# A change to a kernel

A Trainium2 kernel in raw Bass. Each change is traced through the code before it is run; then its result is given, and at the end why.

## The inputs

From the reference program:

~~~python
kernel_name = 'mk_flamingo_gated_d1_seqx_r4_b667d5'
~~~

The reference program's inputs, by name, type and shape:

~~~text
x: float32 [4, 512, 256]
ctx_1024: float32 [4, 1601, 256]
itok_BxS_0_511: int32 [4, 512]
g_xattn: float32 [1]
g_ffn: float32 [1]
L0_xattn_Wq: float32 [256, 256]
L0_xattn_Wkv: float32 [512, 256]
L0_xattn_Wo: float32 [256, 256]
L0_ffn_gate_w: float32 [8, 256]
L0_ffn_w1: float32 [8, 256, 1024]
L0_ffn_b1: float32 [8, 1024]
L0_ffn_w2: float32 [8, 1024, 256]
L0_ffn_b2: float32 [8, 256]
~~~

## The kernel

This version passes the check below. Parts that the changes do not touch are left out, as marked.

~~~python
from contextlib import ExitStack, nullcontext
import concourse.bass as bass
from concourse import mybir
P = 128
F32 = mybir.dt.float32
F16 = mybir.dt.float16
BF16 = mybir.dt.bfloat16
I32 = mybir.dt.int32
U8 = mybir.dt.uint8
U32 = mybir.dt.uint32
ALU = mybir.AluOpType
ACT = mybir.ActivationFunctionType
AX_X = mybir.AxisListType.X
HEADS, WIN, TOP_K = 16, 4, 2
EPS = 1e-5
MASKED = -3.0e38
X_SCALE, W_SCALE, H_SCALE = 64.0, 64.0, 4.0
W_UNSCALE = 1.0 / (H_SCALE * W_SCALE) / W_SCALE
def flamingo_layer(nc, x, ctx_in, seg, g_xattn, g_ffn, Wq, Wkv, Wo, gate_w, w1, b1, w2, b2, out):
    B, S, D = x.shape
    CTX = ctx_in.shape[1]
    E, _, F = w1.shape
    T = B * S // P
    TPB = S // P
    HD = D // HEADS
    KC = D // P
    FC = F // P
    NT = T * TOP_K + E - 1
    FULL = T * TOP_K
    N_TOK = B * S
    CHUNKS = CTX // P
    CTX_ROWS = CTX + WIN - 1
    SLOTS, HOME = 8, 4
    LATE = T - 4
    SEEN = T - 5
    UNITS = 4 * E
    UC = KC * F // 2
    assert TPB == 4 and KC == 2 and FC == 8 and T == 16 and UNITS == 2 * T and D == 256
    XD = D + E
    b2_split = nc.dram_tensor("b2_split", (2, E, D), F16).ap()
    xd = nc.dram_tensor("tokens_split", (N_TOK, XD), F32).ap()
    kv_near = [nc.dram_tensor(f"near_rows_{b}", (P, 2 * D), F32).ap() for b in range(B)]
    kv_all = nc.dram_tensor("all_rows", (B * CTX_ROWS, 2 * D), F32).ap()
# ... lines 44 to 53 left out
    with ExitStack() as ctx:
        def sb(name, shape, dt):
            return ctx.enter_context(nc.sbuf_tensor(name, shape, dt))
        def sem(name):
            return ctx.enter_context(nc.semaphore(name))
# ... lines 59 to 61 left out
        WT = sb("WT", [P, 2, KC, D], F32)
# ... lines 63 to 139 left out
        def over(i, *dims, spare=spare):
            names = " ".join("abc"[:len(dims)])
            n = 1
            for d in dims:
                n *= d
            return spare[:, i:i + n].rearrange(f"p ({names}) -> p {names}", **dict(zip("abc", dims)))
# ... lines 146 to 192 left out
        tile_e = over(1860, NT).bitcast(I32)
        tile_p = over(1900, NT).bitcast(I32)
# ... lines 195 to 205 left out
        ps = ctx.enter_context(nc.psum_tensor("ps", [P, 8, 512], F32))
# ... lines 207 to 240 left out
        def wait(eng, name, value):
            if not isinstance(value, int) or value > 0:
                eng.wait_ge(s[name], value)
        def slot(u):
            c = u % SLOTS
            if c < HOME:
                return sel[:, c, :, :]
            spot = 16 + 2 * (c - HOME)
            return w_parts[:, spot:spot + 2, :, :].rearrange("p u a c -> p (u a c)").bitcast(F32)\
                .rearrange("p (j c) -> p j c", j=WIN)
        def tiles_in(t, *lags):
            return [0 <= t + lag < T for lag in lags]
        def expert_steps(step, lead, lag):
            for q in range(-lead, NT + lag):
                step(q, q % 4, lambda d: 0 <= q + d < NT)
        def turned_at(u):
            return ps_x2T[:, 0:256] if u < LATE else ps[:, 2 * (u % 2), 0:256]
        def logits_at(u):
            return ps_logit[:, 0:E] if u < LATE or u % 2 else ps[:, 1, 0:E]
        def x2T_at(u):
            return x2T[:, :, :] if u < LATE else late_x2T[:, u % 2, :, :]
        def split_at(u):
            return xsplit[:, u % 3, :] if u < T - 3 else late_split[:, u - T + 3, :]
        def norm_call(u):
            return u // 2 if u < LATE else u - LATE // 2
        def inverse(some):
            return r_rs[:, some].rearrange("p (t o) -> p t o", o=1).to_broadcast([P, some.stop - some.start, E])
        def tile_count(eng):
            return eng.value_load(tiles_i[0:1, 0:1], min_val=FULL, max_val=NT)
        def filled(eng, tiles, q):
            return eng.If(tiles > q) if q >= FULL else nullcontext()
        def turned(eng, q):
            if q == 0:
                eng.wait_ge(s["xT_ok"], 1)
            else:
                eng.wait_ge(s[f"xT_in{q % 2}"], (q + 1) // 2 * 16)
        def at(v):
            return slice(v, v + 1) if isinstance(v, int) else bass.ds(v, 1)
        def spread_mid(ap, n):
            return ap.rearrange("p (o c) -> p o c", o=1).to_broadcast([P, n, ap.shape[1]])
        def place(v):
            return w_parts[:, at(v), :, :].rearrange("p u a c -> p (u a c)").bitcast(F32)
        def part(v, a):
            return w_parts[:, at(v), a, :].rearrange("p u c -> p (u c)")
        def unit_places(eng, places, u):
            rank, j = u // 4, u % 4
            if j == 0:
                places[:] = [eng.value_load(order_i[0:1, r:r + 1], min_val=1, max_val=E) if r else 0
                             for r in (rank, rank + 1)]
            before_, own = places
            return own * 4 + (j - 2), before_ * 4 + j if j < 2 else own * 4 + (j - 4)
        def flag(eng):
            eng.wait_ge(s["seg_flag"], 1)
            return eng.value_load(general_i[0:1, 0:1], min_val=0, max_val=1)
        def weights_in(eng, t):
            e, k = t // 2, t % 2
            rows = (w1_rows, w2_rows)[k]
            n = (D, F)[k]
            dst = w_parts[:, 2 * t + 2:2 * t + 4, :, :].rearrange("p u a c -> p (u a c)").bitcast(F32)\
                .rearrange("p (k n) -> p k n", k=n // P)
            eng.dma_start(dst, rows[e * n:e * n + n, :].rearrange("(k p) n -> p k n", p=P)).then_inc(s[f"w_in{k}"], 16)
        @block.sync
        def _(sp):
# ... lines 304 to 308 left out
            def tokens_in(b):
                sp.dma_start(xs[:, TPB * b:TPB * b + TPB, :], x_v[:, TPB * b:TPB * b + TPB, :]).then_inc(s[f"x_in{b}"], 16)
            sp.wait_ge(s["wkv_in"], 16)
            tokens_in(2)
            def chunk(n, done, src, dst):
                sp.dma_start(ctx_g, ctx_rows[bass.ds(src, P), :]).then_inc(s["g_ctx"], 16)
                sp.wait_ge(s["g_kv"], n + 1)
                sp.dma_start(kv_all[bass.ds(dst, P), :], kv_g).then_inc(s["g_stored"], 16)
                wait(sp, "g_stored", done * 16 + 16)
                sp.sem_inc(s["unused"], 1)
# ... lines 319 to 367 left out
            sp.dma_start(b2_rows[0:2, :], b2_split.rearrange("i e n -> i (e n)")).then_inc(s["b2_rows_in"], 16)
            sp.wait_ge(s["rt"], RT_LIST)
            tiles = tile_count(sp)
            def tokens_turned(q):
                with filled(sp, tiles, q):
                    sp.wait_ge(s[f"gathered{q % 4}"], 16 * (q // 4 + 1))
                    wait(sp, "h_ps", q * 2 - 2)
                    sp.dma_start(xT[q % 2], xg16[q % 4], transpose=True).then_inc(s[f"xT_in{q % 2}"], 16)
# ... lines 376 to 380 left out
            sp.wait_ge(s["out_in"], 16 * T)
            wait(sp, "scattered", tiles * 16)
            sp.sem_inc(s["unused"], 1)
        @block.gpsimd
        def _(pool):
# ... lines 386 to 403 left out
            pool.affine_select(out=far_ahead[:, :], in_=far_ahead[:, :], compare_op=ALU.not_equal, fill=4096.0, base=0,
                               pattern=[[-1, P]], channel_multiplier=1).then_inc(s["consts"], 1)
            def first_norms(n, some):
                pool.wait_ge(s["aggr1"], some.stop)
                pool.tensor_scalar(rstd1[:, some], mv1[:, some, 1], EPS, None, ALU.add).then_inc(s["var1"], 1)
                pool.wait_ge(s["var1"], 2 * n - 1)
                pool.tensor_tensor(rstd1[:, some], rstd1[:, some], half[:, some], ALU.pow).then_inc(s["rstd1_ok"], 1)
                pool.wait_ge(s["rstd1_ok"], n)
                pool.tensor_tensor(shift1[:, some], mv1[:, some, 0], rstd1[:, some], ALU.mult).then_inc(s["var1"], 1)
                pool.wait_ge(s["var1"], 2 * n)
                pool.tensor_scalar(shift1[:, some], shift1[:, some], -1.0, None, ALU.mult).then_inc(s["shift1_ok"], 1)
            first_norms(1, slice(0, TPB))
            pool.wait_ge(s["win_ok"], 1)
# ... lines 417 to 419 left out
            def values(u):
                pool.wait_ge(s["prob_ok"], u + 1)
                v = slot(u)[:, :, D:2 * D].rearrange("p j (h d) -> p j h d", d=HD)
                pr = prob[:, u % 2, :, :].rearrange("p j (h o) -> p j h o", o=1).to_broadcast([P, WIN, HEADS, HD])
                pool.tensor_tensor(v, v, pr, ALU.mult).then_inc(s["v_ok"], 1)
            def norms(u, n):
# ... lines 426 to 430 left out
                pool.wait_ge(s["var2_ok"], i + 1)
                pool.tensor_tensor(rstd2[:, some], var2[:, 0:n], half[:, 0:n], ALU.pow).then_inc(s["rstd2_ok"], 1)
                if u == T - 1:
                    return
# ... lines 435 to 438 left out
                last.then_inc(s["shift2_ok"], 1)
            def gather(first, last):
                with pool.If(general < 1):
                    for u in range(first, last):
# ... lines 443 to 454 left out
            def remainder(u):
                pool.wait_ge(s["x2hi_ok"], u + 1)
                pool.tensor_tensor(split_at(u)[:, D:2 * D], x2[:, u % 2, :], split_at(u)[:, 0:D], ALU.subtract)\
                    .then_inc(s["xsplit_ok"], 1)
            def shifts(some, found):
                pool.wait_ge(s["rt"], found)
                first = r_m8[:, some, 0:1].to_broadcast([P, some.stop - some.start, E])
                pool.tensor_tensor(r_tmp[:, some, :], logit[:, some, :], first, ALU.subtract).then_inc(s["shifts_ok"], 1)
            gather(0, TPB)
            first_norms(2, slice(TPB, T))
# ... lines 465 to 468 left out
            for t in range(T - 1):
                if t >= 1:
                    values(t - 1)
                if t >= 4 and t % 2 == 0:
                    norms(t - 4, 2)
                if 0 < t < 3:
# ... lines 475 to 494 left out
            pool.wait_ge(s["rt_exp"], 2)
            pool.wait_ge(s["rt"], RT_CUM)
            late = slice(SEEN, T)
            pool.tensor_scalar(r_p[:, late, :], r_ex[:, late, :], gate2[:, 0:1], None, ALU.mult).then_inc(s["comb_ok"], 1)
            pool.wait_ge(s["comb_ok"], 1)
            pool.tensor_tensor(r_p[:, late, :], r_p[:, late, :], r_m16[:, late, :], ALU.mult).then_inc(s["comb_ok"], 1)
            pool.wait_ge(s["rt"], RT_INVERSE)
            pool.wait_ge(s["comb_ok"], 2)
            pool.tensor_tensor(r_comb[:, late, :], r_p[:, late, :], inverse(late), ALU.mult).then_inc(s["comb_ok"], 1)
# ... lines 504 to 507 left out
            pool.wait_ge(s["comb_in"], 32)
            pool.wait_ge(s["rt"], RT_SLOT)
            tiles = []
            def moe(q, k, live):
                if live(1):
                    if q == -1:
                        pool.wait_ge(s["rt"], RT_LIST)
                        tiles.append(tile_count(pool))
                    with filled(pool, tiles[0] if tiles else None, q + 1):
                        e = pool.value_load(tile_e[0:1, at(q + 1)], min_val=0, max_val=E - 1)
                        turned(pool, q + 1)
                        pool.tensor_tensor(slot_w[:, at(q + 1)], xg[(k + 1) % 4][:, bass.ds(e + D, 1)], valid[:, at(q + 1)],
                                           ALU.mult).then_inc(s["slot_w_ok"], 1)
                if live(4):
                    with filled(pool, tiles[0] if tiles else None, q + 4):
                        wait(pool, "slot_w_ok", q + 1)
                        pool.indirect_dma_start(xg[k], None, xd, bass.IndirectOffsetOnAxis(slot_row[:, at(q + 4)], 0))\
                            .then_inc(s[f"gathered{k}"], 16)
                if live(-1):
                    if q == 1:
                        pool.wait_ge(s["out_in"], 16 * T)
                    with filled(pool, tiles[0] if tiles else None, q - 1):
                        wait(pool, "scattered", q * 16 - 16)
                        pool.wait_ge(s["y_ok"], q)
                        pool.indirect_dma_start(out_rows, bass.IndirectOffsetOnAxis(slot_row[:, at(q - 1)], 0),
                                                y_sb[(k + 3) % 4], None, compute_op=ALU.add).then_inc(s["scattered"], 16)
            expert_steps(moe, 4, 1)
            wait(pool, "scattered", tiles[0] * 16)
            pool.sem_inc(s["unused"], 1)
        @block.scalar
        def _(act):
# ... lines 539 to 554 left out
            def chunk(n):
                act.wait_ge(s["g_ctxT_ps"], n + 1)
                act.activation(ctxT_g.rearrange("p k c -> p (k c)"), ps[:, 6, 0:256], ACT.Copy).then_inc(s["g_ctxT"], 1)
                act.wait_ge(s["g_kv_ps"], n + 1)
                act.activation(kv_g, ps[:, 5, :], ACT.Copy).then_inc(s["g_kv"], 1)
            with act.If(general > 0):
                with act.Fori(0, B * (CHUNKS + 1)) as n:
                    chunk(n)
            def keys_values(b):
                act.wait_ge(s["kv_ps"], b + 1)
                act.activation(kv_sb[:, b, :], kv_bank[b], ACT.Copy).then_inc(s["kv_ok"], 1)
            keys_values(0)
            def first_x(u):
                act.wait_ge(s["shift1_ok"], 1 if u < TPB else 2)
                wait(act, "xnT_ps", u - 1)
                act.activation(xn[:, u % 2, :], xs[:, u, :], ACT.Identity, scale=rstd1[:, u:u + 1],
                               bias=shift1[:, u:u + 1]).then_inc(s["xn_ok"], 1)
            def first_turned(u):
                act.wait_ge(s["xnT_ps"], u + 1)
                wait(act, "q_ps", u)
                act.activation(xnT[:, :, :].rearrange("p k c -> p (k c)"), ps_t[:, 0:256], ACT.Copy)\
                    .then_inc(s["xnT_ok"], 1)
            def exponentials(t):
                act.wait_ge(s["shifted"], t + 1)
                act.activation(weight[t % 2].rearrange("p j h -> p (j h)"),
                               score[t % 2].rearrange("p j h -> p (j h)"), ACT.Exp,
                               scale=float(HD) ** -0.5).then_inc(s["exped"], 1)
            def attended(u):
                act.wait_ge(s["aT_ps"], u + 1)
                wait(act, "o_ps", u)
                act.activation(aT[:, :, :].rearrange("p k c -> p (k c)"), ps_a[:, 0:256], ACT.Copy)\
                    .then_inc(s["aT_ok"], 1)
            def second_x(u):
                n, c = u % 2, u % 4
                act.wait_ge(s["shift2_ok"], norm_call(u) + 1)
                wait(act, "x2T_ps", u - 1)
                wait(act, "xsplit_ok", u - 1)
                act.activation(x2[:, n, :], xs[:, u, :], ACT.Identity, scale=rstd2[:, c:c + 1],
                               bias=shift2[:, c:c + 1]).then_inc(s["x2_ok"], 1)
            def first_half(u):
                if u < T - 1:
                    act.wait_ge(s["x2_ok"], u + 1)
                else:
                    act.wait_ge(s["x2_last"], 1)
                if u < T - 3:
                    wait(act, f"xd_out{u % 3}", 16 * (u // 3))
                act.activation(split_at(u)[:, 0:D], x2[:, u % 2, :], ACT.Copy).then_inc(s["x2hi_ok"], 1)
            def token_out(u):
                act.wait_ge(s["xsplit_ok"], u + 1)
                act.dma_start(xd_v[u][:, 0:D], split_at(u).bitcast(F32)).then_inc(s[f"xd_out{u % 3}"], 16)
            def second_turned(u):
                act.wait_ge(s["x2T_ps"], u + 1)
                wait(act, "logit_ps", u if u < LATE else u - 1)
                act.activation(x2T_at(u).rearrange("p k c -> p (k c)"), turned_at(u), ACT.Copy).then_inc(s["x2T_ok"], 1)
            def logits_kept(u):
                act.wait_ge(s["logit_ps"], u + 1)
                act.activation(logit[:, u, :], logits_at(u), ACT.Copy, scale=1.0 / X_SCALE).then_inc(s["logit_ok"], 1)
            def exponentials_of(some, n):
                act.wait_ge(s["shifts_ok"], n)
                act.activation(r_ex[:, some, :], r_tmp[:, some, :], ACT.Exp).then_inc(s["rt_exp"], 1)
            first_x(0)
            act.wait_ge(s["wT_ps"], 1)
# ... lines 617 to 633 left out
            act.activation(gateT[:, :, :].rearrange("p k c -> p (k c)"), ps[:, 3, 0:KC * E], ACT.Copy)\
                .then_inc(s["small_T"], 1)
            act.activation(b1T[:, :], ps[:, 3, 64:64 + E * FC], ACT.Copy).then_inc(s["small_T"], 1)
            act.wait_ge(s["small_in"], 64)
            act.activation(tanh_g[:, :], gates[:, :], ACT.Tanh).then_inc(s["gates_t"], 1)
# ... lines 639 to 686 left out
            token_out(T - 1)
            act.wait_ge(s["rt"], RT_COMB)
            act.dma_start(xd_comb[:, 0:SEEN, :], r_comb[:, 0:SEEN, :]).then_inc(s["comb_in"], 16)
            exponentials_of(slice(SEEN, T), 2)
# ... lines 691 to 707 left out
            def split_weights(u):
                raw, to = unit_places(act, places, u)
                wait(act, "w_lo_ok", u - 1)
                act.activation(part(to, 0), place(raw), ACT.Copy, scale=W_SCALE).then_inc(s["w_hi_ok"], 1)
            act.wait_ge(s["rt"], RT_ORDER)
            for k in range(2):
                act.wait_ge(s[f"w_in{k}"], 16 * E)
# ... lines 715 to 717 left out
            act.activation(xT[0].rearrange("p a c -> p (a c)"), ps_x16[:, 0:512], ACT.Copy).then_inc(s["xT_ok"], 1)
            def moe(q, k, live):
                if live(0):
                    n = k % 2
                    with filled(act, tiles, q):
                        e = act.value_load(tile_e[0:1, at(q)], min_val=0, max_val=E - 1)
                        biases = b1T[:, bass.ds(e * FC, FC)]
                        for c in range(FC):
                            if c % 4 == 0:
                                act.wait_ge(s["h_ps"], q * 2 + (c // 4 + 1))
                                wait(act, "hlo_ok", q * 2 - 4 + (c // 4 + 1))
                            act.activation(h32[n][:, c * P:c * P + P], ps_h[n][:, c * P:c * P + P], ACT.Silu,
                                           bias=biases[:, c:c + 1], scale=1.0 / (X_SCALE * W_SCALE))\
                                .then_inc(s["silu_ok"], 1)
                if q < UNITS - 4:
                    split_weights(q + 4)
                if q == 0:
                    act.wait_ge(s["from_ps"], 1)
                    act.activation(e_from[:, :], ps_from[0:E, 0:1], ACT.Copy).then_inc(s["from_ok"], 1)
                    act.wait_ge(s["from_ok"], 1)
                    act.activation(e_prev[:, :], ones16[0:E, :], ACT.Copy, scale=e_from[:, 0:1]).then_inc(s["prev_ok"], 1)
            act.wait_ge(s["rt"], RT_LIST)
            tiles = tile_count(act)
            expert_steps(moe, 2, 0)
        @block.tensor
        def _(pe):
            def spin(n, bank=5):
                for _ in range(n):
                    pe.matmul(ps[:, bank, 0:P], ones16[:, :], ones16[:, :], start=True, stop=True)
# ... lines 747 to 752 left out
            pe.transpose(ps[0:1, 6, 0:T], seg_top[:, :], ident[0:T, 0:T]).then_inc(s["seg_top_ps"], 1)
            def context_turn(b, bank, first):
                for c in range(KC):
                    mm = pe.transpose(ps[:, bank, first + c * P:first + c * P + P], ctx0[:, b, c * P:c * P + P], ident[:, :])
                return mm
            pe.wait_ge(s["ctx_in0"], 16)
# ... lines 759 to 766 left out
            def keys_values(b):
                pe.wait_ge(s["ctxT_ok"], (b + 1) // 2 + 1)
                for c in range(KC):
                    mm = pe.matmul(kv_bank[b], ctxT[:, b, c, :], WkvT[:, c, :], start=(c == 0), stop=(c == KC - 1))
                mm.then_inc(s["kv_ps"], 1)
# ... lines 772 to 775 left out
            def chunk(n):
                pe.wait_ge(s["g_ctx"], n * 16 + 16)
                for c in range(KC):
                    mm = pe.transpose(ps[:, 6, P * c:P * c + P], ctx_g[:, c * P:c * P + P], ident[:, :])
                mm.then_inc(s["g_ctxT_ps"], 1)
                pe.wait_ge(s["g_ctxT"], n + 1)
                for c in range(KC):
                    mm = pe.matmul(ps[:, 5, :], ctxT_g[:, c, :], WkvT[:, c, :], start=(c == 0), stop=(c == KC - 1))
                mm.then_inc(s["g_kv_ps"], 1)
            with pe.If(general > 0):
                with pe.Fori(0, B * (CHUNKS + 1)) as n:
                    chunk(n)
                pe.wait_ge(s["g_kv"], B * (CHUNKS + 1))
# ... lines 789 to 795 left out
            def query(u):
                if u == 0:
                    pe.wait_ge(s["wT_ok"], 1)
                pe.wait_ge(s["xnT_ok"], u + 1)
                wait(pe, "kprod", u - 1)
                for c in range(KC):
                    mm = pe.matmul(ps_q[u % 2][:, 0:D], xnT[:, c, :], WqT[:, c, :], start=(c == 0), stop=(c == KC - 1))
                mm.then_inc(s["q_ps"], 1)
            def first_turn(u):
                pe.wait_ge(s["xn_ok"], u + 1)
                wait(pe, "xnT_ok", u)
                for c in range(KC):
                    mm = pe.transpose(ps_t[:, c * P:c * P + P], xn[:, u % 2, c * P:c * P + P], ident[:, :])
                mm.then_inc(s["xnT_ps"], 1)
            def values(u):
                wait(pe, "aT_ok", u)
                for c in range(KC):
                    if u < T - 1:
                        pe.wait_ge(s["v_ok"], u + 1)
                    else:
                        pe.wait_ge(s["v_ok_dve"], c + 1)
                    for j in range(WIN):
                        mm = pe.matmul(ps_a[:, c * P:c * P + P], slot(u)[:, j, D + c * P:D + c * P + P],
                                       ident[:, :], start=(j == 0), stop=(j == WIN - 1))
                mm.then_inc(s["aT_ps"], 1)
            def outputs(u):
                pe.wait_ge(s["aT_ok"], u + 1)
                wait(pe, "x1_ok", u)
                for c in range(KC):
                    mm = pe.matmul(ps_o[:, 0:D], aT[:, c, :], WoT[:, c, :], start=(c == 0), stop=(c == KC - 1))
                mm.then_inc(s["o_ps"], 1)
# ... lines 827 to 842 left out
            def logits(u):
                pe.wait_ge(s["x2T_ok"], u + 1)
                if u == LATE:
                    pe.wait_ge(s["kprod"], T - 1)
                elif u > LATE:
                    pe.wait_ge(s["logit_ok"], u - 1)
                for c in range(KC):
                    mm = pe.matmul(logits_at(u), x2T_at(u)[:, c, :], gateT[:, c, :], start=(c == 0), stop=(c == KC - 1))
                mm.then_inc(s["logit_ps"], 1)
# ... lines 852 to 863 left out
            for c in range(KC):
                pe.transpose(ps[:, 3, c * E:c * E + E], gate_raw[:, c * P:c * P + P], ident[0:E, 0:E])
            pe.transpose(ps[:, 3, 64:64 + E * FC], b1_raw, ident[0:E * FC, 0:E * FC]).then_inc(s["small_ps"], 1)
            query(1)
            first_turn(2)
# ... lines 869 to 903 left out
            spin(36)
            pe.wait_ge(s["rt"], RT_CUM)
            last = r_cum[:, :, T - 1:T].rearrange("p e o -> p (e o)")
            pe.matmul(ps_members, ones16[:, :], last, start=True, stop=True).then_inc(s["rt_ps"], 1)
# ... lines 908 to 913 left out
            spin(48)
            pe.wait_ge(s["rt"], RT_FIRST)
            pe.matmul(ps_span[0:E, 0:1], r_first[0:1, :], ident[0:1, 0:1], start=True, stop=True)
            pe.matmul(ps_span[0:E, 1:2], r_first[0:1, :], ident[0:1, 0:1], start=True, stop=False)
            pe.matmul(ps_span[0:E, 1:2], r_tf[0:1, :], ident[0:1, 0:1], start=False, stop=True).then_inc(s["span_ps"], 1)
            def rows_into_list(first, last):
                for n in range(first, last):
                    mm = pe.matmul(ps_list[:, 1:NT + 1], row_hot[:, n // 2, :, n % 2], col_tok[:, n // 2, :, n % 2],
                                   start=(n == 0), stop=(n == 2 * T - 1))
                return mm
# ... lines 924 to 928 left out
            spin(8)
            pe.wait_ge(s["rt"], RT_ROWS)
            rows_into_list(0, 8)
            spin(4)
            pe.wait_ge(s["rt"], RT_ROWS + 1)
            rows_into_list(8, 16)
            pe.wait_ge(s["tables"], TABLES)
# ... lines 936 to 938 left out
            pe.matmul(ps_tile[:, 0:NT], e_pad[:, :], e_new[:, :], start=True, stop=True).then_inc(s["tile_ps"], 1)
            pe.wait_ge(s["rt"], RT_ROWS + 2)
            rows_into_list(16, 24)
            spin(2)
            pe.wait_ge(s["rt"], RT_ROWS + 3)
            rows_into_list(24, 2 * T).then_inc(s["list_ps"], 1)
            spin(72)
            pe.wait_ge(s["rt"], RT_LIST)
            tiles = tile_count(pe)
            before_of = [pe.alloc_register(f"before_{n}") for n in range(8 + NT - FULL - 4)]
            expert_of = [pe.alloc_register(f"expert_{n}") for n in range(8 + NT - FULL - 4)]
            w_bytes = w_parts[:, :, :, :].rearrange("p u a c -> p (u a c)").bitcast(U8)
            def block_byte(register, top):
                return pe.snap(pe.snap(register, min_val=0, max_val=top) * (4 * 2 * UC * 2))
            def weights_at(first, unit, part, column, n):
                return w_bytes[:, bass.ds(first + (((unit * 2 + part) * UC + column) * 2), n * 2)].bitcast(F16)
            def up_chunk(q, n, c, first):
                products = []
                for kc in range(KC):
                    hi = weights_at(first, kc, 0, c * P, P)
                    lo = weights_at(first, kc, 1, c * P, P)
                    products += [(hi, xT[n][:, kc, :]), (hi, xT[n][:, KC + kc, :]), (lo, xT[n][:, kc, :])]
                for i, (w, xx) in enumerate(products):
                    mm = pe.matmul(ps_h[n][:, c * P:c * P + P], w, xx, start=(i == 0), stop=(i == len(products) - 1))
                if c % 4 == 3:
                    mm.then_inc(s["h_ps"], 1)
            def down_chunk(q, n, c, first, e):
                both = weights_at(first, KC + c // 4, 0, c % 4 * D, 2 * UC).rearrange("p (a c) -> p a c", a=2)[:, :, 0:D]
                rhi = weights_at(first, KC + c // 4, 0, c % 4 * D, D)
                hi, lo = h_hi[n][:, c * P:c * P + P], h_lo[n][:, c * P:c * P + P]
                sides = ps_y[n].rearrange("p (a c) -> p a c", a=2)
                if c < FC - 1:
                    pe.matmul(sides, hi, both, start=(c == 0), stop=False)
                    if c == 0:
                        pe.matmul(ps_y[n][:, 0:D], sixteen[:, :], b2_of(e), start=False, stop=False)
                    mm = pe.matmul(ps_y[n][:, 0:D], lo, rhi, start=False, stop=False)
                    if c == FC // 2 - 1:
                        mm.then_inc(s["y_half"], 1)
                else:
                    pe.matmul(ps_y[n][:, 0:D], lo, rhi, start=False, stop=False)
                    pe.matmul(sides, hi, both, start=False, stop=True).then_inc(s["y_ps"], 1)
            def first_tokens():
                pe.wait_ge(s["gathered0"], 16)
                for h in range(4):
                    mm = pe.transpose(ps_x16[:, h * P:h * P + P], xg16[0][:, h * P:h * P + P], ident16[:, :])
                mm.then_inc(s["xT_ps"], 1)
            b2_bytes = b2_rows[:, :].bitcast(U8)
            def b2_of(register):
                return b2_bytes[:, bass.ds(pe.snap(pe.snap(register, min_val=0, max_val=E - 1) * (D * 2)), D * 2)]\
                    .bitcast(F16)
            first_place = []
            def register(t):
                return t % 8 if t < FULL + 4 else 8 + t - FULL - 4
            def registers_for(t):
                n, some = register(t), slice(t, min(t + 4, NT))
                count = some.stop - some.start
                pe.reg_load(before_of[n:n + count], tile_p[0:1, some])
                pe.reg_load(expert_of[n:n + count], tile_e[0:1, some])
            def moe(q, k, live):
                n = (k + 1) % 2
                if q == -2:
                    registers_for(0)
                    first_place.append(block_byte(before_of[0], E))
                    first_tokens()
                if q == 0:
                    pe.wait_ge(s["rt"], RT_PREV)
                    pe.matmul(ps_from[0:E, 0:1], r_prev[0:1, :], ident[0:1, 0:1], start=True, stop=True)\
                        .then_inc(s["from_ps"], 1)
                if q == 2:
                    pe.wait_ge(s["prev_ok"], 1)
                    pe.matmul(ps_prev[:, 0:NT], e_prev[:, :], e_own[:, :], start=True, stop=True)\
                        .then_inc(s["prev_ps"], 1)
                if q == 1:
                    pe.wait_ge(s["b2_rows_in"], 16)
                if k == 3 and q < FULL - 4:
                    pe.wait_ge(s["w_lo_ok"], q + 3)
                if k == 1 and 0 < q < FULL:
                    pe.wait_ge(s["w_lo_ok"], q + 3)
                up, down = before_of[register(min(q + 1, NT - 1))], expert_of[register(max(q - 1, 0))]
                if q + 1 >= FULL:
                    with filled(pe, tiles, q - 1):
                        first = block_byte(down, E - 1)
                        pe.wait_ge(s["hlo_ok"], q * 2)
                        wait(pe, "y_ok", q - 2)
                        for c in range(FC):
                            down_chunk(q - 1, n, c, first, down)
                    if live(1):
                        with filled(pe, tiles, q + 1):
                            first = block_byte(up, E)
                            turned(pe, q + 1)
                            for c in range(FC):
                                up_chunk(q + 1, n, c, first)
                else:
                    if q == -1:
                        spin(6)
                    if live(1):
                        up_first = first_place[0] if q == -1 else block_byte(up, E)
                        turned(pe, q + 1)
                    if live(-1):
                        down_first = block_byte(down, E - 1)
                        wait(pe, "y_ok", q - 2)
                    for c in range(FC):
                        if c % 4 == 0:
                            wait(pe, "hlo_ok", q * 2 - 1 + c // 4)
                        if live(1):
                            up_chunk(q + 1, n, c, up_first)
                        if live(-1):
                            down_chunk(q - 1, n, c, down_first, down)
                if k == 2 and q + 2 < FULL + 4:
                    if q == 2:
                        pe.wait_ge(s["rt"], RT_PLACES)
                    registers_for(q + 2)
                if q == FULL - 4:
                    registers_for(FULL + 4)
            expert_steps(moe, 2, 1)
        @block.vector
        def _(dve):
            v = nc.vector
            dve.wait_ge(s["consts"], 11)
            v.tensor_copy(ident16[:, :], ident[:, :]).then_inc(s["cast_consts"], 1)
            v.tensor_copy(iota[:, :], iota_i[:, :]).then_inc(s["cast_consts"], 1)
            v.tensor_copy(tok_f[:, :], tok_i[:, :]).then_inc(s["cast_consts"], 1)
            v.tensor_copy(twice[:, :, :], iota_i[:, :].rearrange("p (r o) -> p r o", o=1).to_broadcast([P, P, 2]))\
                .then_inc(s["cast_consts"], 1)
            v.tensor_copy(tok16[:, :], tok_i[:, :])
            dve.wait_ge(s["cast_consts"], 4)
            v.tensor_scalar(steps[:, :], iota[:, 0:T], float(P), None, ALU.mult).then_inc(s["cast_consts"], 1)
            v.tensor_tensor(eye[:, :, :], spread_mid(iota[:, 0:E], E),
                            iota[:, 0:E].rearrange("p (e o) -> p e o", o=1).to_broadcast([P, E, E]), ALU.is_equal)\
                .then_inc(s["cast_consts"], 1)
            dve.wait_ge(s["cast_consts"], 6)
            v.tensor_scalar(tok_e[:, :, :], eye[:, :, :], tok_f[:, 0:1], None, ALU.mult).then_inc(s["cast_consts"], 1)
            v.tensor_scalar(e_row[:, :], ones16[0:E, :], tok_f[0:E, 0:1], -1.0, ALU.mult, ALU.add)\
                .then_inc(s["cast_consts"], 1)
            v.tensor_scalar(row16[:, :], ones16[:, 0:E], tok_f[:, 0:1], -1.0, ALU.mult, ALU.add)\
                .then_inc(s["cast_consts"], 1)
            dve.wait_ge(s["seg_in"], 16)
            v.tensor_copy(segr[:, :], segr_i[:, :]).then_inc(s["seg_f"], 1)
            dve.wait_ge(s["seg_f"], 1)
            v.tensor_reduce(seg_top[:, :], segr[:, :], AX_X, ALU.max).then_inc(s["seg_top_ok"], 1)
            dve.wait_ge(s["segt_ps"], 1)
            v.tensor_scalar(segt[:, :], ps[:, 7, 0:T], 0.0, None, ALU.max).then_inc(s["segt_ok"], 1)
            dve.wait_ge(s["segt_ok"], 1)
            for j in range(WIN):
                v.tensor_scalar(mask[:, :, j], segt[:, :], float(j), MASKED, ALU.is_lt, ALU.mult)
            v.tensor_scalar(win_f[:, :], segt[:, :], float(1 - WIN), 0.0, ALU.add, ALU.max).then_inc(s["segt_ok"], 1)
            dve.wait_ge(s["segt_ok"], 2)
            v.tensor_scalar(win_near[:, :], win_f[:, :], float(P - WIN), None, ALU.min)
            for b in range(B):
                last = v.tensor_scalar(win_all[:, TPB * b:TPB * b + TPB], win_f[:, TPB * b:TPB * b + TPB],
                                       float(CTX - 1), float(b * CTX_ROWS), ALU.min, ALU.add)
            last.then_inc(s["win_ok"], 1)
            dve.wait_ge(s["seg_top_ps"], 1)
            v.tensor_reduce(seg_max[:, :], ps[0:1, 6, 0:T], AX_X, ALU.max).then_inc(s["seg_max_ok"], 1)
            dve.wait_ge(s["seg_max_ok"], 1)
            v.tensor_scalar(general_i[:, :], seg_max[:, :], float(P), None, ALU.is_ge).then_inc(s["seg_flag"], 1)
            dve.wait_ge(s["wkvT_ps"], 1)
            v.tensor_copy(WkvT[:, 1, :], ps[:, 3, :]).then_inc(s["wkvT_ok1"], 1)
            def first_norm(b):
                dve.wait_ge(s[f"x_in{b}"], 16)
                for t in range(TPB * b, TPB * b + TPB):
                    v.bn_stats(st1[:, t, :], xs[:, t, :]).then_inc(s["stats1"], 1)
                for t in range(TPB * b, TPB * b + TPB):
                    dve.wait_ge(s["stats1"], t + 1)
                    v.bn_aggr(mv1[:, t, :], st1[:, t, :]).then_inc(s["aggr1"], 1)
# ... lines 1104 to 1143 left out
            def residual(u):
                if u == 0:
                    dve.wait_ge(s["gates_t"], 1)
                dve.wait_ge(s["o_ps"], u + 1)
                row = xs[:, u, :]
                v.scalar_tensor_tensor(out=row, in0=ps_o[:, 0:D], scalar=tanh_g[:, 0:1], in1=row,
                                       op0=ALU.mult, op1=ALU.add).then_inc(s["x1_ok"], 1)
                dve.wait_ge(s["x1_ok"], u + 1)
                v.bn_stats(st2[:, :], row).then_inc(s["stats2"], 1)
            def second_moments(u):
                dve.wait_ge(s["stats2"], u + 1)
                wait(dve, "shift2_ok", norm_call(u - 4) + 1 if u >= 4 else 0)
                v.bn_aggr(mv2[:, u % 4, :], st2[:, :]).then_inc(s["aggr2"], 1)
# ... lines 1157 to 1168 left out
            def link(ins):
                done[0] += 1
                ins.then_inc(s["rt"], 1)
                dve.wait_ge(s["rt"], done[0])
            def by_expert(ap):
                return ap.rearrange("p (t o) -> p t o", o=1).to_broadcast([P, ap.shape[1], E])
            experts = iota[:, 0:E]
            def top_two(some):
                dve.wait_ge(s["logit_ok"], some.stop)
                for t in range(some.start, some.stop):
                    ins = v.max(r_m8[:, t, :], logit[:, t, :])
                link(ins)
                for t in range(some.start, some.stop):
                    ins = v.max_index(r_i8[:, t, :], r_m8[:, t, :], logit[:, t, :])
                link(ins)
            def chosen(some):
                n = some.stop - some.start
                found = r_i8[:, some, 0:2].rearrange("p t (a o) -> p a t o", o=1).to_broadcast([P, 2, n, E])
                numbers = experts.rearrange("p (a t e) -> p a t e", a=1, t=1).to_broadcast([P, 2, n, E])
                link(v.tensor_tensor(r_oh[:, :, some, :], found, numbers, ALU.is_equal))
                link(v.tensor_tensor(r_m16[:, some, :], r_oh[:, 0, some, :], r_oh[:, 1, some, :], ALU.add))
            def last_x():
                dve.wait_ge(s["rstd2_ok"], norm_call(T - 1) + 1)
                dve.wait_ge(s["x2T_ps"], T - 2)
                dve.wait_ge(s["x2hi_ok"], T - 2)
                dve.wait_ge(s["xsplit_ok"], T - 2)
                c = (T - 1) % 4
                v.tensor_scalar(x2[:, 1, :], xs[:, T - 1, :], mv2[:, c:c + 1, 0], rstd2[:, c:c + 1], ALU.subtract, ALU.mult)\
                    .then_inc(s["x2_last"], 1)
# ... lines 1198 to 1236 left out
            link(v.tensor_tensor(r_at[:, :, :, :].rearrange("p a t e -> p a (t e)"),
                                 r_oh[:, :, :, :].rearrange("p a t e -> p a (t e)"),
                                 spread_mid(r_from[:, :, :].rearrange("p t e -> p (t e)"), 2), ALU.mult))
            with nc.allow_low_precision(reason="one whole number below 8192 and zeros"):
                link(v.tensor_reduce(r_slot[:, :, :], r_at[:, :, :, :], AX_X, ALU.add))
            slots = r_slot[:, :, :].rearrange("p a t -> p (a t)")
# ... lines 1243 to 1249 left out
            v.memset(ps_list[:, 0:1], 0.0)
            v.memset(tile_p[:, 0:4], 0)
            def count(ins):
                done[0] += 1
                ins.then_inc(s["rt"], 1)
            def spread_pairs(ap, n):
                return ap.rearrange("p (n o i) -> p n o i", o=1, i=2).to_broadcast([P, ap.shape[1] // 2, n, 2])
            def over_pairs(n, width):
                return twice[:, 0:width, :].rearrange("p (o r) i -> p o r i", o=1).to_broadcast([P, n, width, 2])
            halves_of = [slice(T // 2 * h, T // 2 * h + T // 2) for h in range(2)]
            for h in range(2):
                count(v.tensor_tensor(col_tok[:, halves_of[h], :, :], over_pairs(T // 2, NT),
                                      spread_pairs(r_col[:, T * h:T * h + T], NT), ALU.is_equal))
            for h in range(2):
                dve.wait_ge(s["rt"], RT_HOT + 1 + h)
                count(v.tensor_tensor(col_tok[:, halves_of[h], :, :], col_tok[:, halves_of[h], :, :],
                                      spread_pairs(tok16[:, :], NT), ALU.mult))
            for first in range(0, 2 * T, 8):
                count(v.tensor_tensor(row_hot[:, first // 2:first // 2 + 4, :, :], over_pairs(4, P),
                                      spread_pairs(r_row[:, first:first + 8], P), ALU.is_equal))
                if first == 0:
                    assert done[0] == RT_ROWS
                if first == 8:
                    dve.wait_ge(s["span_ok"], 1)
                    v.tensor_scalar(e_ended[:, :], iota[0:E, 0:NT], e_col[:, 1:2], None, ALU.is_ge).then_inc(s["tables"], 1)
# ... lines 1275 to 1280 left out
            link(v.tensor_tensor(r_by[:, :, :], r_by[:, :, :], spread_mid(iota[:, 1:E + 1], E), ALU.mult))
            with nc.allow_low_precision(reason="one small whole number and zeros"):
                link(v.tensor_reduce(order_i[:, 1:E + 1], r_by[:, :, :], AX_X, ALU.add))
            assert done[0] == RT_ORDER
# ... lines 1285 to 1297 left out
            v.tensor_scalar(valid[:, :], listed, 0.5, None, ALU.is_gt)
            link(v.tensor_copy(tile_e[:, :], l_tile[:, NT:2 * NT]))
            assert done[0] == RT_LIST
            def experts_above():
                link(v.tensor_scalar(r_key[:, :], r_rank[:, :], -1.0, None, ALU.add))
                above = r_key[:, :].rearrange("p (e o) -> p e o", o=1).to_broadcast([P, E, E])
                link(v.tensor_tensor(r_by[:, :, :], spread_mid(r_rank[:, :], E), above, ALU.is_equal))
                link(v.tensor_tensor(r_by[:, :, :], r_by[:, :, :], spread_mid(iota[:, 1:E + 1], E), ALU.mult))
                link(v.tensor_reduce(r_prev[:, :], r_by[:, :, :], AX_X, ALU.add))
                assert done[0] == RT_PREV
            places = []
            def split_weights(u):
                raw, to = unit_places(dve, places, u)
                dve.wait_ge(s["w_hi_ok"], u + 1)
                v.scalar_tensor_tensor(out=part(to, 1), in0=place(raw), scalar=W_SCALE, in1=part(to, 0),
                                       op0=ALU.mult, op1=ALU.subtract).then_inc(s["w_lo_ok"], 1)
            for u in range(2):
                split_weights(u)
            tiles = tile_count(dve)
            def halves(q, n, h):
                cols = slice(512 * h, 512 * h + 512)
                dve.wait_ge(s["silu_ok"], q * FC + 4 * (h + 1))
                wait(dve, "y_ps" if h else "y_half", q - 1)
                v.tensor_scalar(h_hi[n][:, cols], h32[n][:, cols], H_SCALE, None, ALU.mult).then_inc(s["hhi_ok"], 1)
                dve.wait_ge(s["hhi_ok"], q * 2 + (h + 1))
                v.scalar_tensor_tensor(out=h_lo[n][:, cols], in0=h32[n][:, cols], scalar=H_SCALE,
                                       in1=h_hi[n][:, cols], op0=ALU.mult, op1=ALU.subtract).then_inc(s["hlo_ok"], 1)
            def moe(q, k, live):
                n, m = k % 2, (k + 1) % 2
                if q == -2:
                    experts_above()
                if q == 2:
                    dve.wait_ge(s["prev_ps"], 1)
                    link(v.tensor_copy(tile_p[:, 4:NT], ps_prev[:, 4:NT]))
                    assert done[0] == RT_PLACES
                if live(0):
                    with filled(dve, tiles, q):
                        halves(q, n, 1)
                if q < UNITS - 4:
                    split_weights(q + 4)
                if q + 1 >= FULL:
                    if live(-1):
                        rows_out(q, k, m)
                if live(1):
                    with filled(dve, tiles, q + 1):
                        halves(q + 1, m, 0)
                if q + 1 < FULL and live(-1):
                    rows_out(q, k, m)
            def rows_out(q, k, m):
                with filled(dve, tiles, q - 1):
                    dve.wait_ge(s["y_ps"], q)
                    dve.wait_ge(s["slot_w_ok"], q)
                    wait(dve, "scattered", q * 16 - 64)
                    v.tensor_scalar(y_low[m], ps_y[m][:, D:2 * D], slot_w[:, at(q - 1)], None, ALU.mult)\
                        .then_inc(s["y_low_ok"], 1)
                    wait(dve, "y_low_ok", q)
                    v.scalar_tensor_tensor(out=y_sb[(k + 3) % 4], in0=ps_y[m][:, 0:D], scalar=slot_w[:, at(q - 1)],
                                           in1=y_low[m], op0=ALU.mult, op1=ALU.add).then_inc(s["y_ok"], 1)
            expert_steps(moe, 2, 1)
RT_SEEN, RT_COMB = 2, 8
RT_TOP, RT_CUM, RT_INVERSE, RT_FIRST, RT_HOT, RT_ROWS, RT_ORDER = 10, 13, 15, 22, 27, 32, 38
RT_SLOT, RT_LIST, RT_PREV, RT_PLACES = 42, 45, 49, 50
TABLES = 3
_INS = ["x", "ctx_1024", "itok_BxS_0_511", "g_xattn", "g_ffn", "L0_xattn_Wq", "L0_xattn_Wkv", "L0_xattn_Wo",
        "L0_ffn_gate_w", "L0_ffn_w1", "L0_ffn_b1", "L0_ffn_w2", "L0_ffn_b2"]
def kernel(**inputs):
# ... lines 1364 to 1369 left out
    for name in _INS:
        a = _np.ascontiguousarray(inputs[name])
        arrays[f"in_{name}"] = a
        args.append(nc.dram_tensor(f"in_{name}", a.shape, _mybir.dt.from_np(a.dtype), kind="ExternalInput").ap())
    shape = inputs["x"].shape
    args.append(nc.dram_tensor("out_0", shape, _mybir.dt.float32, kind="ExternalOutput").ap())
# ... lines 1376 to 1379 left out
~~~

## The check

Each version is built for the chip and then run in the instruction-level simulator with its race detector on. The run must end, and the outputs must be finite and agree with the reference within bounds. A version can fail by a data race, a semaphore race, a deadlock, NaN or inf, wrong values, a read of memory that it has not written, or a refusal by the build. The simulator fills memory that was never written with NaN and refuses most reads of bytes that still belong to an earlier tile. The race detector takes semaphore waits and drains, with what follows from them, as order. Queue order serves between TensorE's matmuls and transposes, except in the row-tile case below; on another engine it does not order a compute instruction's write after an earlier compute instruction's read, whatever the distance. It also counts as data races, when nothing orders them, two engines on one PSUM bank and 32-partition quadrant, reads included; two matmuls from different row tiles of one tiling mode into one bank and quadrant; and two Pool instructions in which different Q7 cores both read or both write the same 16 partitions, the cores being counted from each operand's start partition. A wait on an engine's compute instruction covers its earlier compute instructions. Most reads of SBUF or PSUM bytes last written under another tensor's name are refused, padding included.

## Change 1, to the kernel above

~~~diff
--- before.py
+++ after.py
@@ -989,15 +989,14 @@
             first_place = []
             def register(t):
                 return t % 8 if t < FULL + 4 else 8 + t - FULL - 4
-            def registers_for(t):
+            def registers_for(t, registers, table):
                 n, some = register(t), slice(t, min(t + 4, NT))
                 count = some.stop - some.start
-                pe.reg_load(before_of[n:n + count], tile_p[0:1, some])
-                pe.reg_load(expert_of[n:n + count], tile_e[0:1, some])
+                pe.reg_load(registers[n:n + count], table[0:1, some])
             def moe(q, k, live):
                 n = (k + 1) % 2
                 if q == -2:
-                    registers_for(0)
+                    registers_for(0, before_of, tile_p)
                     first_place.append(block_byte(before_of[0], E))
                     first_tokens()
                 if q == 0:
@@ -1016,6 +1015,16 @@
                     pe.wait_ge(s["w_lo_ok"], q + 3)
                 up, down = before_of[register(min(q + 1, NT - 1))], expert_of[register(max(q - 1, 0))]
                 if q + 1 >= FULL:
+                    def up_half(h):
+                        with filled(pe, tiles, q + 1):
+                            first = block_byte(up, E)
+                            if h == 0:
+                                turned(pe, q + 1)
+                                pe.wait_ge(s["silu_ok"], (q - 1) * FC + 4)
+                            for c in range(4 * h, 4 * h + 4):
+                                up_chunk(q + 1, n, c, first)
+                    if live(1):
+                        up_half(0)
                     with filled(pe, tiles, q - 1):
                         first = block_byte(down, E - 1)
                         pe.wait_ge(s["hlo_ok"], q * 2)
@@ -1023,11 +1032,7 @@
                         for c in range(FC):
                             down_chunk(q - 1, n, c, first, down)
                     if live(1):
-                        with filled(pe, tiles, q + 1):
-                            first = block_byte(up, E)
-                            turned(pe, q + 1)
-                            for c in range(FC):
-                                up_chunk(q + 1, n, c, first)
+                        up_half(1)
                 else:
                     if q == -1:
                         spin(6)
@@ -1044,12 +1049,16 @@
                             up_chunk(q + 1, n, c, up_first)
                         if live(-1):
                             down_chunk(q - 1, n, c, down_first, down)
-                if k == 2 and q + 2 < FULL + 4:
-                    if q == 2:
-                        pe.wait_ge(s["rt"], RT_PLACES)
-                    registers_for(q + 2)
-                if q == FULL - 4:
-                    registers_for(FULL + 4)
+                if q == 2:
+                    pe.wait_ge(s["rt"], RT_PLACES)
+                if k == 2 and 0 < q < FULL:
+                    registers_for(q + 2, before_of, tile_p)
+                if k == 0 and q < FULL + 4:
+                    registers_for(q, expert_of, tile_e)
+                if q == 5:
+                    registers_for(FULL + 4, before_of, tile_p)
+                if q == 7:
+                    registers_for(FULL + 4, expert_of, tile_e)
             expert_steps(moe, 2, 1)
         @block.vector
         def _(dve):
~~~

### Trace

1. Diff by hunk.
- `registers_for` takes a register list and a table, and issues one `reg_load` instead of two.
- At `q == -2` only `before_of` is loaded, from `tile_p[0:1, 0:4]`.
- In the tail (`q + 1 >= FULL`) the up product of tile q+1 is cut in two. Chunks 0..3 go before the down product of tile q-1, behind a new wait on `silu_ok`; chunks 4..7 go after it. Touched: `ps_h[n]`, `xT[n]`, `h_ps`, `xT_in*`, `silu_ok`.
- The loads at the end of a step now come at different q for the two lists. The `RT_PLACES` wait at q = 2 stands alone.

2. Numbers. T = 16 and `UNITS == 2 * T` give E = 8, FULL = 32, NT = 39. Each list has 8 + 7 - 4 = 11 registers. `register(t)` is t % 8 below 36, and 8, 9, 10 for 36, 37, 38. `expert_steps(moe, 2, 1)` runs q = -2..39 with k = q % 4, so q = -2 has k = 2 and q = -1 has k = 3.

3. Does every up product find its `before_of` register? Step q uses tile q+1. q = -1, 0, 1, 2 use tiles 0..3, loaded at q = -2; q = -1 uses `first_place[0]`, snapped right after that load. The end of q = 2 loads tiles 4..7 into registers 4..7, and q = 3 uses tile 4. The end of q = 6 loads 8..11 into registers 0..3, whose tiles 0..3 were last used at q = 2. The last load of this kind is q = 30, tiles 32..35; q = 31 uses tile 32, q = 34 uses tile 35. Tile 36 at q = 35 reads register 8, loaded at q = 5 from `slice(36, 39)`, count 3. Closed. The old second load of tiles 0..3 at q = -2 was a repeat, and `0 < q` drops it.

4. Does every down product find its `expert_of` register? Step q uses tile q-1, and `live(-1)` first holds at q = 1. At q = -2, -1, 0 `down` is only a Python reference to `expert_of[0]`; the `block_byte(down, E - 1)` in the steady branch stands under `if live(-1)`. The end of q = 0 loads tiles 0..3, used at q = 1..4. The end of q = 4 loads 4..7, used at q = 5..8. The end of q = 8 loads 8..11 over registers 0..3, last used at q = 4. The end of q = 32 loads 32..35, used at q = 33..36; the old contents 24..27 were last used at q = 28. Tiles 36..38 are loaded at q = 7 and used at q = 37..39. At q = 36 `q < FULL + 4` is false, so nothing is reloaded, and nothing needs to be. Closed.

5. Are the tables written before these loads? `tile_e` is written by the link that reaches `RT_LIST`, which PE waits for before `tile_count(pe)`. `tile_p[:, 0:4]` is set to 0 by a DVE memset earlier on DVE than that same increment. `tile_p[:, 4:NT]` comes with `RT_PLACES`, and `if q == 2: pe.wait_ge(s["rt"], RT_PLACES)` precedes the load of 4..7 in the same step; the q = 5 load of 36..38 is later still. `prev_ps`, which DVE needs for it, is issued by PE at the start of q = 2, so the wait makes no cycle.

6. Tail, PSUM. At q = 31, n = (3 + 1) % 2 = 0: tile 32 writes `ps_h[0]`, last used by tile 30. The old order had `hlo_ok >= 62` in front. Now chunks 0..3 have only `silu_ok >= 30 * 8 + 4 = 244`. ACT increments `silu_ok` once per chunk in tile order, 8 per tile, so 244 means tile 30's chunks 0..3 have been read. The increments sit on the ACT instructions themselves, so they mark completion.

7. Could ACT still be reading tile 30's chunks 4..7 in the same bank as the new writes? Chunks 0..3 cover columns 0..511, which is 2 KiB in fp32 and so one bank; 4..7 cover the next 512. The `ps_h` definition is left out, but a chunk matmul within one bank and the steady branch, which starts chunk 0 after `hlo_ok >= 2q - 1` (the first half only), use the same split. The Trainium skill's PSUM page states that different banks do not collide. DVE reads `h32`, not `ps_h`. Nothing printed puts the halves into one bank.

8. Second half: `up_half(1)` comes after the down block, which has `pe.wait_ge(s["hlo_ok"], q * 2)`, meaning both halves of tile q-1 are converted and hence all 8 silus are finished. If `tiles > q + 1`, then `tiles > q - 1`, so that wait has run whenever up_half(1) runs. Middle trip q = 34: tile 35, n = 1, first wait 33 * 8 + 4 = 268, then `hlo_ok >= 68`. Last q = 37: tile 38, 36 * 8 + 4 = 292, then 74. At q = 38 `live(1)` is false and only down runs.

9. Does the earlier up half overwrite or outrun something else? ACT's silu of tile q+1 writes `h32[n]` only after `hlo_ok >= 2(q+1) - 4 + 1 = 2q - 1`, tile q-1's first half. DVE writes `h_hi[n]` for tile q+1 after `y_half >= q`, which is tile q-1's chunk 3 on PE, and its second half after `y_ps >= q`. So the down operands are held without the old queue order. `xT[n]` is overwritten for tile q+3 only after `h_ps >= 2(q+3) - 2 = 2q + 4`, both halves of tile q+1. Closed.

10. Accumulation. Each `up_chunk` starts and ends its own group before another group in that bank begins, and the down groups lie in `ps_y`. No `start` falls into an open group between the halves, provided `ps_y` and `ps_h` are in different banks, as the interleaved steady branch also needs.

11. Deadlock? At step q `up_half(0)` waits for `silu_ok` of tile q-1, whose `h_ps` was given at q-2 for the steady steps and q-2 in the tail. ACT needs `hlo_ok >= 2(q-1) - 4 + 1`, tile q-3; DVE needs for it downs up to q-4 or so, and `rows_out` in DVE step q-2 needs `y_ps >= q-2`, given by PE step q-2. `turned` needs the gather of tile q+1, which Pool issues at its step q-3 after `y_ok >= q-4`. SP's turn needs `h_ps >= 2q`, tiles through q-1. None wants down(q-1) of the present step. ACT's `h_ps >= 2(q+1) + 1` is met by chunk 3, as the order of increments is unchanged.

12. Semaphores and build. `silu_ok` is raised by ACT alone, in order, so the new wait has one meaning. DMA 34 cannot raise `xT_in0` before PE has passed its wait for 32. The new snaps are made inside each `If` from the same registers; up to 14 more are made, and the steady branch makes many more of the same kind.

13. Weighing: the riskiest new access is the write of chunks 0..3 into `ps_h[n]` before the `hlo_ok` wait; `pe.wait_ge(s["silu_ok"], (q - 1) * FC + 4)` closes it, and `y_half` protects the down operands. The register schedules match on all trips. What remains is the unseen bank layout and register supply. The forecast is a pass.

Verdict before the run: it passes the check (chance of passing: 92 in 100).

### Result

The version passed the check.

## Why change 1 passed

A near version failed with a data race:

~~~text
PsumBankConflict: PSUM bank conflict (core 0): PE WRITE(ps) and the earlier Activation READ(ps) both use PSUM bank 1, partitions 0-31, and nothing orders them: the earlier instruction is Activation instruction #461 and engine PE is only synchronized with Activation instructions through #457.
Prior Instruction I-5199 : ACT Activation out=[dt.float32@sel_set+2432:[[8192, 128], [1, 128]]] in=[dt.float32@ps_set+896:[[4096, 128], [1, 128]], dt.float32@b1T_set:R[Activation_tmp_5197][[64, 128], [1, 1]], 0.000244140625, 0] func=ActivationFunctionType.Silu  update:S[silu_ok]++1
[cut]
~~~

From that version to this one:

~~~diff
--- before.py
+++ after.py
@@ -1021,4 +1021,5 @@
                             if h == 0:
                                 turned(pe, q + 1)
+                                pe.wait_ge(s["silu_ok"], (q - 1) * FC + 4)
                             for c in range(4 * h, 4 * h + 4):
                                 up_chunk(q + 1, n, c, first)
~~~

The riskiest access is the write of chunks 0..3 of tile q+1 into `ps_h[n]` ahead of `pe.wait_ge(s["hlo_ok"], q * 2)`. ACT may still be reading tile q-1 from that bank. The line `pe.wait_ge(s["silu_ok"], (q - 1) * FC + 4)` closes it, because its value means that ACT has finished chunks 0..3 of tile q-1.

The near version differs only by that line, and its run shows a PE write against an ACT read in bank 1. The read at `ps_set+896` fits chunk 3 of a `ps_h[0]` starting at column 512. The layout is left out, so this is likely. PE was synchronized through #457 and the read is #461, four later. That fits step q = 31: step 30 waits for `hlo_ok` 60, which covers tile 29, and chunks 0..3 of tile 30 follow. With the line PE waits for 30 * 8 + 4 = 244.

Chunks 4..7 still follow the `hlo_ok` wait. In the kernel before the change that wait preceded all eight chunks.

The rule is in the message and on the Trainium skill's PSUM page: two engines must not use one bank and quadrant unordered. On a chip such an overlap raises `PSUM_COLLISION`. The near version on a chip: not run.

The trace in hindsight. The forecast was right. Step 6 decided it: the new wait at q = 31 is for 244, which covers tile 30's chunks 0..3, where the old order had `hlo_ok` 62. Steps 7 and 10 rested on the left-out definitions of `ps_h` and `ps_y`. The pass shows that the checker found no bank conflict between the halves or with the down product in this run, and the near message's column 896 fits chunk 3 at the end of bank 1. The pass also settles for this run the register loads of steps 3 to 5 and the absence of a deadlock in step 11. It settles nothing about timing on a chip.

To carry over. When a matmul block is moved ahead of a wait that also kept its PSUM bank free, find the bank's last reader on the other engine and check that a wait before the first moved write counts through that reader's last access to the bank.
